# A change to a kernel

A Trainium2 kernel in raw Bass. Each change is traced through the code before it is run; then its result is given, and at the end why.

## The inputs

The reference program's inputs, by name, type and shape:

~~~text
x: float32 [12500, 128]
src: int32 [200000]
dst: int32 [200000]
edge_attr_4: float32 [200000, 4]
edge_weight: float32 [200000]
node_vec1: float32 [12500, 1]
L0_gnn_sc_ws: float32 [32, 32]
L0_gnn_sc_wv: float32 [32, 32]
L0_gnn_lin1_ws: float32 [32, 32]
L0_gnn_lin1_wv: float32 [32, 32]
L0_gnn_fc_w1: float32 [8, 64]
L0_gnn_fc_w2: float32 [64, 64]
L0_gnn_fc_w3: float32 [64, 128]
L0_gnn_lin2_ws: float32 [64, 32]
L0_gnn_lin2_wv: float32 [64, 32]
L0_gnn_alpha_w: float32 [64, 1]
~~~

## The kernel

This version passes the check below. Parts that the changes do not touch are left out, as marked.

~~~python
from contextlib import ExitStack
from dataclasses import dataclass
import numpy as np
import concourse.bass as bass
from concourse import mybir
F32 = mybir.dt.float32
I32 = mybir.dt.int32
ALU = mybir.AluOpType
ACT = mybir.ActivationFunctionType
AX_X = mybir.AxisListType.X
P = 128
NODES, DIM = 12500, 128
EDGES = 200000
MUL, RBF, HID = 32, 8, 64
CUTOFF = 6.0
EPS = 1e-5
TILES = 6
GROUP = TILES * P
SLOTS = 4
QUAD = SLOTS * GROUP
ITERS = EDGES // QUAD
assert EDGES - ITERS * QUAD <= GROUP
SEGS = 16
SEG = QUAD // SEGS
UNIT = 2 * SEG
UNITS = QUAD // (2 * UNIT)
EDGES_PAD = (ITERS + 2) * QUAD
GROUPS = (ITERS + 1) * SLOTS
OFFSET = [u * GROUP for u in range(SLOTS)]
PAIRS = TILES // 2
META = 5 * TILES
HALVES = 2
NEAR = P // HALVES
HALF_GROUP = GROUP // HALVES
assert HALF_GROUP == UNIT == PAIRS * P
NO_NODE = 1 << 20
RING = 3
NBLK = -(-NODES // P)
NB = 4
STEPS = NBLK // NB
REST = NBLK - STEPS * NB
REST_ROWS = [min(P, NODES - (STEPS * NB + j) * P) for j in range(REST)]
MSG = 8 * MUL
assert REST == 2 and NB == 4
assert STEPS % RING == 0 and (ITERS - 2 - STEPS) % RING == 0 and NB == 2 * REST
COUNT, COLS = MSG, MSG + 1
ALPHA, L2 = 0, 1 + DIM
EARLY = 22
EARLY0 = 42
PLAIN = EARLY0 - 3 - STEPS
TAIL = NBLK - EARLY * NB
PAIR = 2
assert EARLY0 % RING == 0 and PLAIN % RING == 0 and (EARLY - 1) % RING == 0
assert EARLY0 + EARLY == ITERS - 1 and TAIL == 2 * NB + REST
LAST_ROWS = 112
assert PAIRS * LAST_ROWS >= EDGES - ITERS * QUAD and EDGES - ITERS * QUAD <= HALF_GROUP
WINDOW_STEPS = (9, 14, 19)
WIDEST_STEP = 20
SPAN = 4 * CUTOFF
TINY = 2e-5 / SPAN
FAR = 65536.0 / SPAN
ROUND = 1.5 * 2 ** 23
TURN = float(np.nextafter(np.float32(2 * np.pi), np.float32(0)))
@dataclass(frozen=True)
class Turn:
    i: object
    phase: int
    full: object
    def ahead(self, k):
        steps = self.phase + k
        return Turn(self.i + k, steps % RING, self.full + steps // RING)
def turn_of(i):
    return Turn(i, i % RING, i // RING)
def turn_in(t, first, k):
    start = turn_of(first)
    return Turn(RING * t + first, start.phase, t + start.full).ahead(k)
def at_least(eng, sem, value):
    if not isinstance(value, int) or value > 0:
        eng.wait_ge(sem, value)
def gnn_kernel(nc, x, src, dst, sh, dist, node_vec, sc_ws, sc_wv, lin1_ws, lin1_wv,
               fc_w1, fc_w2, fc_w3, lin2_ws, lin2_wv, alpha_w, out):
    lin_table = nc.dram_tensor("lin_table", [NODES, DIM], F32, kind="Internal").ap()
    near_table = nc.dram_tensor("near_table", [GROUPS * P], F32, kind="Internal").ap()
    skip_table = nc.dram_tensor("skip_table", [NODES, DIM], F32, kind="Internal").ap()
    key_table = nc.dram_tensor("key_table", [GROUPS * GROUP], F32, kind="Internal").ap()
    def node_rows(table, step):
        return table[bass.ds(step * (NB * P), NB * P), :].rearrange("(b p) d -> p b d", p=P)
    def rest_rows(table, j):
        lo = (STEPS * NB + j) * P
        return table[lo:lo + REST_ROWS[j], :]
    def group_blocks():
        return [(b, min(P, GROUPS - b * P)) for b in range(-(-GROUPS // P))]
    GB = len(group_blocks())
    def padded(b):
        return (b * P + group_blocks()[b][1]) * GROUP > EDGES
    def window_steps(b):
        return sum(8 if padded(k) else 7 for k in range(b))
    def blocks(n):
        return NB if n < STEPS else REST
    def edges(i):
        return bass.ds(i * QUAD, QUAD)
    def src_rows(i):
        return src[edges(i)].rearrange("(u h p j) -> p (u h) j", u=SLOTS, h=HALVES, j=PAIRS)
    def by_halves(ap):
        return ap.rearrange("p u (h j) -> p (u h) j", h=HALVES)
    with ExitStack() as top:
        def sb(name, shape, dt=F32, ctx=top):
            return ctx.enter_context(nc.sbuf_tensor(name, shape, dt))
        agg = sb("agg", [P, (NBLK + 1) * COLS])
        ident = sb("ident", [P, P])
        iota1 = sb("iota1", [P, P])
        w1 = sb("w1", [P, SEGS // 2, P])
        w2 = sb("w2", [P, P])
        w3 = sb("w3", [P, 2, P])
        w_sc = sb("w_sc", [P, DIM])
        w_lin2 = sb("w_lin2", [P, 2, L2])
        row_scale = sb("row_scale", [P, NBLK])
        minus_mean = sb("minus_mean", [P, NBLK])
        per_turn = sb("per_turn", [P, 1])
        attr_lin2 = sb("attr_lin2", [P, NBLK])
        dst_f = sb("dst_f", [P, GB, GROUP])
        mean_all = sb("mean_all", [P, NBLK, 2])
        win_lo = sb("win_lo", [P, GB])
        win_hi = sb("win_hi", [P, GB])
        least = sb("least", [P, GB])
        near0 = sb("near0", [P, GB, HALVES])
        near_end = sb("near_end", [P, 1])
        near_at = sb("near_at", [P, 1])
# ... lines 129 to 133 left out
        passes_i = sb("passes_i", [1, 1], I32)
        src_ix = sb("src_ix", [P, RING, SLOTS, TILES], I32)
        OB = 3
        lin_out = sb("lin_out", [P, OB, NB, DIM])
        lin_stored = [top.enter_context(nc.semaphore(f"lin_stored{b}")) for b in range(OB)]
        with ExitStack() as st:
            def s1(name, shape, dt=F32):
                return sb(name, shape, dt, st)
            def sem(name):
                return st.enter_context(nc.semaphore(name))
            XB, HB = 6, 3
# ... lines 145 to 182 left out
            psT = st.enter_context(nc.psum_tensor("psT", [P, 2, NB * P], F32))
            psN = st.enter_context(nc.psum_tensor("psN", [P, 2, NB, DIM], F32))
            psW = st.enter_context(nc.psum_tensor("psW", [P, 512], F32))
            psA = st.enter_context(nc.psum_tensor("psA", [P, 512], F32))
# ... lines 187 to 204 left out
            AGG = (NBLK + 1) * COLS
            PIECES = STEPS - 3
            WEIGHT_STEPS = STEPS - 5
            PAIRS_1 = -(-(STEPS + 1) // 2)
            def pair_cols(m):
                return slice(2 * m * NB, min(2 * (m + 1) * NB, NBLK))
            def first_block(eng, k):
                eng.dma_start(xq[:, 0, k], x[k * P:(k + 1) * P, :]).then_inc(first_block_in[k], 16)
            with nc.Block() as block:
                @block.sync
                def _(sp):
                    def load_x(n):
                        if n < STEPS:
                            sp.dma_start(xq[:, n % XB], node_rows(x, n)).then_inc(x_in[n % XB], 16)
                        else:
                            for r in range(REST):
                                sp.dma_start(xq[0:REST_ROWS[r], n % XB, r], rest_rows(x, r)).then_inc(x_in[n % XB], 16)
                    def store(n):
                        sp.wait_ge(evacuated, n + 1)
                        if n < STEPS:
                            sp.dma_start(node_rows(lin_table, n), lin_out[:, n % OB]).then_inc(lin_stored[n % OB], 16)
                        else:
                            sp.dma_start(rest_rows(lin_table, 0), lin_out[0:REST_ROWS[0], n % OB, 0]).then_inc(lin_stored[n % OB], 16)
                    def weights():
# ... lines 229 to 231 left out
                        for half in range(2):
                            rows = slice(half * HID, (half + 1) * HID)
                            yield w2[rows, rows], fc_w2
                            yield w3[rows, half, :], fc_w3
                        yield w_sc_m[0:MUL, 0:MUL], sc_ws
                        yield w_lin2_m[0:HID, 0, 1:1 + MUL], lin2_ws
# ... lines 238 to 244 left out
                    def load_weights(n):
                        for tile, rows in parts[len(parts) * n // WEIGHT_STEPS:len(parts) * (n + 1) // WEIGHT_STEPS]:
                            sp.dma_start(tile, rows).then_inc(w_edges_in, 16)
# ... lines 248 to 275 left out
                    def normalize(n):
                        pool.wait_ge(mean_ready, n + 1)
                        at_least(pool, transposed, n - 1)
                        k = blocks(n)
                        mean = mean_all[:, n * NB:n * NB + k, 0].unsqueeze(2).to_broadcast([P, k, DIM])
                        pool.tensor_tensor(h[:, n % 2, 0:k, :], xq[:, n % XB, 0:k, :], mean, ALU.subtract).then_inc(h_ready, 1)
# ... lines 282 to 301 left out
                    def sqrt(m):
                        act.wait_ge(mean_ready, min(2 * m + 2, STEPS + 1))
                        cols = pair_cols(m)
                        act.activation(std[:, cols], mean_all[:, cols, 1], ACT.Sqrt, bias=eps[:, 0:1]).then_inc(std_ready, 1)
                    def copy_hT(n):
                        if n <= STEPS:
                            act.wait_ge(transposed, n + 1)
                            if n >= HB:
                                act.wait_ge(lin_done, n - HB + 1)
                            act.activation(hT[:, n % HB, 0:blocks(n) * P], psT[:, n % 2, 0:blocks(n) * P], ACT.Relu).then_inc(hT_ready, 1)
                    def evacuate(n):
                        act.wait_ge(lin_done, n + 1)
                        act.wait_ge(scale_set, n // 2 + 1)
                        at_least(act, lin_stored[n % OB], 16 * (n // OB))
                        for k in range(blocks(n)):
                            blk = n * NB + k
                            last = act.activation(lin_out[:, n % OB, k, :], psN[:, n % 2, k, :], ACT.Copy, scale=row_scale[:, blk:blk + 1])
                        last.then_inc(evacuated, 1)
# ... lines 320 to 342 left out
                    def turn(n):
                        if n <= STEPS:
                            pe.wait_ge(h_ready, n + 1)
                            at_least(pe, hT_ready, n - 1)
                            for k in range(blocks(n)):
                                last = pe.transpose(psT[:, n % 2, k * P:(k + 1) * P], h[:, n % 2, k, :], ident[:])
                            last.then_inc(transposed, 1)
                    def product(n):
                        pe.wait_ge(hT_ready, n + 1)
                        at_least(pe, evacuated, n - 1)
                        for k in range(blocks(n)):
                            last = pe.matmul(psN[:, n % 2, k, :], hT[:, n % HB, k * P:(k + 1) * P], w_lin1[:], start=True, stop=True)
                        last.then_inc(lin_done, 1)
                    def spread_windows():
                        pe.wait_ge(filled, 3)
                        pe.wait_ge(diag_ready, GB)
                        for b, n in group_blocks():
                            last = pe.matmul(psW[:, b * P:b * P + n], ones[0:n, :], base_diag[0:n, b, 0:n], start=True, stop=True)
                        last.then_inc(spread, 1)
                        pe.wait_ge(place_step, 1)
                        pe.wait_ge(attr_ready, 2)
                        for k in range(2):
                            last = pe.matmul(psA[0:1, k * P:(k + 1) * P], widest[:, k:k + 1], ident[:], start=True, stop=True)
                        last.then_inc(span_row, 1)
                    def spread_turns():
                        pe.wait_ge(place_step, 14)
                        pe.matmul(psA[:, 2 * P:2 * P + 1], ones[0:1, :], turns_needed[:, 0:1], start=True, stop=True).then_inc(turns_spread, 1)
# ... lines 370 to 381 left out
                def _(dve):
                    def stats(n):
                        if n > 0:
                            dve.wait_ge(x_in[n % XB], 16 * (len(range(n % XB or XB, n, XB)) + (1 if n < STEPS else REST)))
                        at_least(dve, mean_ready, n - XB + 1)
                        for k in range(blocks(n)):
                            if n == 0:
                                dve.wait_ge(first_block_in[k], 16)
                            last = dve.bn_stats(bn[:, n % XB, k, :], xq[:, n % XB, k, :])
                        last.then_inc(bn_done, 1)
                    def means(n):
                        dve.wait_ge(bn_done, n + 1)
                        for k in range(blocks(n)):
                            last = dve.bn_aggr(mean_all[:, n * NB + k, :], bn[:, n % XB, k, :])
                        last.then_inc(mean_ready, 1)
                    def factor(m):
                        dve.wait_ge(std_ready, m + 1)
                        dve.reciprocal(rstd[:, pair_cols(m)], std[:, pair_cols(m)]).then_inc(rstd_ready, 1)
                    def scale(m):
                        dve.wait_ge(rstd_ready, m + 1)
                        dve.tensor_tensor(row_scale[:, pair_cols(m)], rstd[:, pair_cols(m)], attr_lin[:, pair_cols(m)], ALU.mult).then_inc(scale_set, 1)
# ... lines 403 to 406 left out
                        def halves(rows):
                            return rows.rearrange("p (h e) -> p h e", h=HALVES)
# ... lines 409 to 425 left out
                    def widest_span():
                        dve.wait_ge(win_step, window_steps(GB))
                        dve.tensor_reduce(widest[:, 0:1], near_span[:], AX_X, ALU.max).then_inc(near_step, 1)
                        dve.wait_ge(near_step, 1)
                        dve.tensor_reduce(widest[:, 1:2], span[:], AX_X, ALU.max).then_inc(place_step, 1)
                        dve.memset(win_at[:], float(-P)).then_inc(place_step, 1)
# ... lines 432 to 466 left out
                    def near_turns():
                        dve.wait_ge(turns_spread, 1)
                        dve.tensor_scalar(near_end[:], psA[:, 2 * P:2 * P + 1], float(NEAR), None, ALU.mult).then_inc(place_step, 1)
                        dve.tensor_scalar(near_at[:], psA[:, 2 * P:2 * P + 1], -1.0, float(NEAR), ALU.add, ALU.mult).then_inc(place_step, 1)
                    for w in (w_lin1, w_sc_m, w1, w2, w_lin2_m, w3):
                        dve.memset(w[:], 0.0).then_inc(weights_zeroed, 1)
                    stats(0)
# ... lines 474 to 516 left out
                    dve.tensor_scalar(w1[:], w1[:], per_harmonic[:, 0:1], float(-CUTOFF / (SPAN * np.pi)), ALU.mult, ALU.mult).then_inc(const_step, 1)
                    dve.tensor_scalar(w3[:], w3[:], float(HID ** -0.5), None, ALU.mult).then_inc(const_step, 1)
        passes = nc.values_load(passes_i[0:1, 0:1], min_val=1, max_val=-(-NODES // NEAR) * NBLK + 1)
        with ExitStack() as st:
            def s2(name, shape, dt=F32):
                return sb(name, shape, dt, st)
            sems = []
            def sem(name):
                sems.append(st.enter_context(nc.semaphore(name)))
                return sems[-1]
            key_all = s2("key_all", [P, 2, GROUP])
            w_sb = key_all
            assert GB == 3
            harm = s2("harm", [P, RING, SLOTS, 4 * TILES])
            key_of = s2("key_of", [P, RING, SLOTS, TILES])
            near_at_node = s2("near_at_node", [P, RING, SLOTS])
            lin_g = s2("lin_g", [P, SLOTS * TILES, DIM])
            dist_in = s2("dist_in", [P, RING, SEG])
            far = s2("far", [P, SEG])
# ... lines 536 to 551 left out
            h2 = s2("h2", [P, 2, UNIT])
            onehot = s2("onehot", [P, SLOTS, TILES, NEAR])
            lin_sh = s2("lin_sh", [P, TILES, 3, MUL])
            dot = s2("dot", [P, 2, TILES, MUL])
            lin_sh0 = s2("lin_sh0", [P, 2, TILES, DIM])
            w_s = s2("w_s", [P, TILES, MUL])
            msg = s2("msg", [P, 2, TILES, MSG + 1])
            early_l2 = s2("early_l2", [P, NB // PAIR, PAIR, L2])
            early_pre = s2("early_pre", [P, NB])
# ... lines 561 to 566 left out
            ps_skip = st.enter_context(nc.psum_tensor("ps_skip", [P, NB * P], F32))
            ps_early = ps_skip[:, 0:PAIR * L2].rearrange("p (b c) -> p b c", c=L2)
            ps_h1 = st.enter_context(nc.psum_tensor("ps_h1", [P, 512], F32))
            ps_h2 = st.enter_context(nc.psum_tensor("ps_h2", [P, 512], F32))
            ps_w = st.enter_context(nc.psum_tensor("ps_w", [P, 8 * P], F32))
            ps_near = st.enter_context(nc.psum_tensor("ps_near", [P, 512], F32))
            ps_sums = st.enter_context(nc.psum_tensor("ps_sums", [P, 512], F32))
            ps_meta = st.enter_context(nc.psum_tensor("ps_meta", [P, 512], F32))
            ps_k, ps_quot = ps_meta[:, SLOTS * META:SLOTS * META + SEG], ps_meta[:, 512 - SEG:]
            assert SLOTS * META + 2 * SEG <= 512
            def last_group(i):
                return isinstance(i, int) and i == ITERS
            def sums_bank(i):
                return ps_h1 if last_group(i) else ps_sums
            def ps_nodes(i):
                return sums_bank(i)[:, 0:COLS]
# ... lines 583 to 601 left out
            w_ready, w_copied, w_read = sem("w_ready"), sem("w_copied"), sem("w_read")
# ... lines 603 to 612 left out
            def w_part(u, i):
                return w_sb[:, u % 2, :].rearrange("p (t w c) -> p t w c", t=TILES, c=MUL)[:, :, i, :]
            def held(i):
                return slice(0, TILES, HALVES) if isinstance(i, int) and i == ITERS else slice(0, TILES)
            def landed(s, u):
                if isinstance(s.i, int) and s.i == ITERS:
                    return 16 * (TILES * ITERS + PAIRS)
                return 16 * (TILES * RING * s.full + TILES * (s.phase + 1))
            def wait_rows(eng, s, u):
                eng.wait_ge(gathered[u], landed(s, u))
            def slot_tiles(s, u):
                return lin_g[:, u * TILES:(u + 1) * TILES]
            def loads(s):
                return 16 * (s.full + 1)
            def src_loads(s):
                return 16 * (s.full + (1 if s.phase else 0))
            def ps_slot(u):
                return ps_meta[:, u * META:(u + 1) * META]
            def ps_key(u):
                return ps_slot(u)[:, 4 * TILES:]
            def harm_col(t):
                return 4 * (t % HALVES * PAIRS + t // HALVES)
            def sh_vec(u):
                in_psum = ps_slot(u)[:, 0:4 * TILES].rearrange("p (t m) -> p t m", m=4)
                return in_psum[:, :, 1:4].unsqueeze(3).to_broadcast([P, TILES, 3, MUL])
            def lin_s(s, u):
                return slot_tiles(s, u)[:, :, 0:MUL]
            def lin_v(s, u):
                return slot_tiles(s, u)[:, :, MUL:].rearrange("p t (m c) -> p t m c", m=3)
            REST_X = 16 * REST
            SKIP_STORES = 16 * (REST + STEPS)
            def skip_rows(i):
                return [(b, REST_ROWS[b]) for b in range(REST)] if isinstance(i, int) else [(b, P) for b in range(NB)]
            def skip_block(i, b):
                return STEPS * NB + b if isinstance(i, int) else i * NB + (b - NB)
            KEY_STEPS = HALVES
            NEAR_FIRST, NEAR_PER = GB + 3, 2
            NEAR_STEPS = [NEAR_FIRST + NEAR_PER * (b + 1) for b in range(GB)]
            def early_block(n, b):
                return agg[:, bass.ds((n * NB + b) * COLS, COLS)]
            def early_pairs(n, k):
                return n * (NB // PAIR) + k
            def message(u):
                m = msg[:, u % 2]
                vec = m[:, :, 2 * MUL:MSG].rearrange("p t (m o c) -> p t m o c", m=3, o=2)
                return m[:, :, 0:MUL], m[:, :, MUL:2 * MUL], vec[:, :, :, 0, :], vec[:, :, :, 1, :]
            def spread_m(ap):
                return ap.unsqueeze(2).to_broadcast([P, TILES, 3, MUL])
            assert [s.num for s in sems] == list(range(sems[0].num, sems[0].num + len(sems)))
            with nc.Fori(0, passes):
                nc.sync.sem_clear(range(sems[0].num, sems[0].num + len(sems)))
                nc.all_engine_barrier()
                with nc.Block() as block:
                    @block.sync
                    def _(sp):
                        def load_src(s):
                            sp.dma_start(by_halves(src_ix[:, s.phase]), src_rows(s.i)).then_inc(src_in[s.phase], 16)
                        def load_harm(s):
                            sp.dma_start(harm[:, s.phase].rearrange("p u (h k) -> p (u h) k", h=HALVES),
                                         sh[edges(s.i), :].rearrange("(u h p j) m -> p (u h) (j m)", u=SLOTS, h=HALVES, j=PAIRS)).then_inc(harm_in[s.phase], 16)
                        def load_key(s):
                            sp.dma_start(key_of[:, s.phase], key_table[edges(s.i)].rearrange("(u p t) -> p u t", u=SLOTS, t=TILES)).then_inc(key_in[s.phase], 16)
                        def load_near(s):
                            sp.dma_start(near_at_node[:, s.phase], near_table[bass.ds(s.i * (SLOTS * P), SLOTS * P)].rearrange("(u p) -> p u", p=P),
                                         allow_slow_non_contiguous=True).then_inc(near_in[s.phase], 16)
                        def load_dist(s):
                            part = dist[edges(s.i)].rearrange("(s c) -> s c", c=SEG)
                            sp.dma_start(dist_in[:, s.phase], part.unsqueeze(1).to_broadcast([SEGS, RBF, SEG])).then_inc(dist_landed[s.phase], 16)
                        def load_rest():
                            for b, rows in skip_rows(0):
                                sp.dma_start(x_in[0:rows, b], rest_rows(x, b)).then_inc(x_landed, 16)
                        def load_step(n):
                            sp.dma_start(x_in[:], node_rows(x, n)).then_inc(x_landed, 16)
                        def store_skip(i):
                            sp.wait_ge(skip_ready, i + 1)
                            if isinstance(i, int):
                                for b, rows in skip_rows(0):
                                    sp.dma_start(rest_rows(skip_table, b), x_in[0:rows, b]).then_inc(rows_stored, 16)
                            else:
                                sp.dma_start(node_rows(skip_table, i - 1), x_in[:]).then_inc(rows_stored, 16)
                        def load_early(s):
                            n = s.i - EARLY0
                            sp.wait_ge(rows_stored, SKIP_STORES + (0 if isinstance(n, int) and n == 0 else 16 * (n - 1)))
                            sp.dma_start(early_rows[s.phase], node_rows(skip_table, n)).then_inc(early_in[s.phase], 16)
                        def store_early(s):
                            n = s.i - EARLY0
                            sp.wait_ge(early_ready, early_pairs(n, NB // PAIR))
                            sp.dma_start(node_rows(out, n), early_rows[s.phase]).then_inc(rows_stored, 16)
# ... lines 701 to 704 left out
                        def store_keys(b):
                            n = group_blocks()[b][1]
                            sp.wait_ge(near_step, NEAR_STEPS[b])
                            sp.dma_start(near_table[b * P * P:(b * P + n) * P].rearrange("(g e) -> g e", e=P), near_key[0:n, b, :]).then_inc(near_out, 16)
                            sp.wait_ge(key_step, KEY_STEPS * (b + 1))
                            sp.dma_start(key_table[b * P * GROUP:(b * P + n) * GROUP].rearrange("(g e) -> g e", e=GROUP),
                                         key_all[0:n, b % 2, :]).then_inc(key_out[b], 16)
# ... lines 712 to 740 left out
                                store_skip(s.i)
                            if store:
                                store_early(s.ahead(-1))
                        body(turn_of(0), share=True)
                        with sp.Fori(0, STEPS // RING) as t:
                            for k in range(RING):
                                body(turn_in(t, 1, k), share=True)
                        with sp.Fori(0, PLAIN // RING) as t:
                            for k in range(RING):
                                body(turn_in(t, 1 + STEPS, k))
                        for i in range(1 + STEPS + PLAIN, EARLY0):
                            body(turn_of(i))
                        body(turn_of(EARLY0), early=True)
                        with sp.Fori(0, (EARLY - 1) // RING) as t:
                            for k in range(RING):
                                body(turn_in(t, EARLY0 + 1, k), early=True, store=True)
                        store_early(turn_of(EARLY0 + EARLY - 1))
                        sp.wait_ge(gathered[0], landed(turn_of(ITERS), 0))
                        sp.wait_ge(gathered[SLOTS - 1], landed(turn_of(ITERS - 1), SLOTS - 1))
                        sp.wait_ge(src_in[0], src_loads(turn_of(RING * (ITERS // RING))))
                        load_src(turn_of(0))
                        for c in range(RING):
                            last = turn_of(ITERS - (ITERS - c) % RING)
                            sp.wait_ge(src_in[c], src_loads(last) + (0 if c else 16))
                            sp.wait_ge(key_in[c], loads(last))
                            sp.wait_ge(harm_in[c], loads(last))
                            sp.wait_ge(near_in[c], loads(last))
                            sp.wait_ge(dist_landed[c], loads(turn_of(ITERS + 1 - (ITERS + 1 - c) % RING)))
                        sp.wait_ge(x_landed, REST_X + 16 * STEPS)
                        for c in range(RING):
                            sp.wait_ge(early_in[c], 16 * len(range(c, EARLY, RING)))
                        sp.wait_ge(rows_stored, SKIP_STORES + 16 * EARLY)
                    @block.gpsimd
                    def _(pool):
                        def gather(s, u, first=False):
                            if not first:
                                if u == 0:
                                    pool.wait_ge(src_in[s.phase], src_loads(s))
                                pool.wait_ge(near_ready, s.i * SLOTS + u - SLOTS + 1)
                                pool.nop(nofuse=True)
                            rows = slice(0, LAST_ROWS if isinstance(s.i, int) and s.i == ITERS else P)
                            tiles = range(TILES)[held(s.i)]
                            for k, t in enumerate(tiles):
                                if not first and k == 2:
                                    pool.wait_ge(h2_done, s.i * SLOTS + u)
                                    pool.nop(nofuse=True)
                                if not first and k == 4:
                                    pool.wait_ge(sums_ready, s.i * SLOTS + u - SLOTS + 1)
                                    pool.nop(nofuse=True)
                                col = t % HALVES * PAIRS + t // HALVES
                                pool.indirect_dma_start(
                                    slot_tiles(s, u)[rows, t, :], None, lin_table,
                                    bass.IndirectOffsetOnAxis(ap=src_ix[rows, s.phase, u, col:col + 1], axis=0)).then_inc(gathered[u], 16)
                        for b in range(OB):
                            pool.wait_ge(lin_stored[b], 16 * (len(range(b, STEPS, OB)) + (REST if b == STEPS % OB else 0)))
                        for u in range(SLOTS):
                            gather(turn_of(0), u, first=True)
                        with pool.Fori(0, (ITERS - 2) // RING) as t:
                            for k in range(RING):
                                for u in range(SLOTS):
                                    gather(turn_in(t, 1, k), u)
                        for u in range(SLOTS):
                            gather(turn_of(ITERS - 1), u)
                        gather(turn_of(ITERS), 0)
                        for u in range(SLOTS):
                            pool.wait_ge(gathered[u], landed(turn_of(ITERS if u == 0 else ITERS - 1), u))
                        pool.dma_reset()
                    @block.tensor
                    def _(pe):
                        def layer1(i, k):
                            i, k = i + k // UNITS, k % UNITS
                            if k == 0:
                                pe.wait_ge(rbf_ready, i + 1)
                            at_least(pe, h1_ready, i * UNITS + k)
                            rows = slice(k * 4 * RBF, (k + 1) * 4 * RBF)
                            for part in range(2):
                                mm = pe.matmul(ps_h1[:, part * SEG:(part + 1) * SEG], w1[rows, 2 * k + part, :], rbf[rows, :],
                                               start=True, stop=True)
                            mm.then_inc(h1_done, 1)
                        def layer2(i, k, first=False):
                            i, k = i + k // UNITS, k % UNITS
                            if first:
                                pe.wait_ge(h1_ready, k + 1)
                            at_least(pe, h2_ready, i * UNITS + k)
                            pe.matmul(ps_h2[:, 0:UNIT], w2[:], h1[:, k % 2, :], start=True, stop=True).then_inc(h2_done, 1)
                        def layer3(i, u):
                            i, u = i + u // SLOTS, u % SLOTS
                            if isinstance(i, int) and (i == ITERS or (i == 0 and u == 0)):
                                pe.wait_ge(h2_ready, i * UNITS + u + 1)
                            at_least(pe, w_copied, i * SLOTS + u)
                            cols = h2[:, u % 2, :].rearrange("p (c j) -> p j c", j=PAIRS)
                            for j in range(PAIRS):
                                mm = pe.matmul(ps_w[:, 2 * j * P:(2 * j + 2) * P], cols[:, j, :], w3[:], start=True, stop=True)
                            mm.then_inc(w_ready, 1)
                        def near_layer(i, u):
                            n = i * SLOTS + u
                            pe.wait_ge(msg_ready, n + 1)
                            if isinstance(i, int) and i == ITERS:
                                pe.wait_ge(near_copied, n)
                            for j in range(PAIRS):
                                for half in range(1 if isinstance(i, int) and i == ITERS else HALVES):
                                    t = j * HALVES + half
                                    mm = pe.matmul(ps_near[half * NEAR:(half + 1) * NEAR, 0:MSG + 1], onehot[:, u, t, :], msg[:, u % 2, t, :],
                                                   start=(j == 0), stop=(j == PAIRS - 1))
                            mm.then_inc(near_ready, 1)
                        def segment_sum(i, u):
                            n = i * SLOTS + u
                            pe.wait_ge(near_copied, n + 1)
                            if not last_group(i):
                                pe.wait_ge(agg_ready, n + 1)
                            pe.matmul(ps_nodes(i), far_hot[:, u, :], near_sums[:, u % 2, :], start=True, stop=True).then_inc(sums_ready, 1)
                        def turn_early(n, k):
                            if isinstance(n, int) and n == 0 and k == 0:
                                pe.wait_ge(skip_ready, STEPS + 1)
                            else:
                                pe.wait_ge(early_kept, early_pairs(n, k))
                            for b in range(PAIR):
                                for c in range(2):
                                    mm = pe.transpose(ps_skip[:, (2 * b + c) * P:(2 * b + c + 1) * P], early_block(n, PAIR * k + b)[:, c * P:(c + 1) * P], ident[:])
                            mm.then_inc(early_turned, 1)
                        def apply_early(n, k):
                            pe.wait_ge(early_copied, early_pairs(n, k) + 1)
                            for b in range(PAIR):
                                for c in range(2):
                                    mm = pe.matmul(ps_early[:, b, :], sumT[:, (2 * b + c) * P:(2 * b + c + 1) * P], w_lin2[:, c, :], start=(c == 0), stop=(c == 1))
                            mm.then_inc(early_done, 1)
                        def turn_rows(i):
                            pe.wait_ge(centered, i + 1)
                            at_least(pe, skip_ready, i)
                            for b, rows in skip_rows(i):
                                mm = pe.transpose(ps_skip[:, b * P:b * P + rows], rows_in[0:rows, b, :], ident[0:rows, 0:rows])
                            mm.then_inc(rows_turned, 1)
                        def skip_layer(i):
                            pe.wait_ge(hT_ready, i + 1)
                            for b, rows in skip_rows(i):
                                mm = pe.matmul(ps_skip[0:rows, b * P:(b + 1) * P], hT_in[:, b * P:b * P + rows], w_sc[:], start=True, stop=True)
                            mm.then_inc(sc_done, 1)
                        layer1(0, 0)
                        layer1(0, 1)
                        layer2(0, 0, first=True)
                        layer1(0, 2)
                        layer2(0, 1, first=True)
                        layer3(0, 0)
                        def body(i, share=False, early=False, finish=False, last=False):
                            for u in range(SLOTS):
                                if share and u == 1:
                                    turn_rows(i)
                                if not last or u + 3 <= SLOTS:
                                    layer1(i, u + 3)
                                if not last or u + 2 <= SLOTS:
                                    layer2(i, u + 2)
                                layer3(i, u + 1)
                                if u > 0:
                                    segment_sum(i, u - 1)
                                elif not isinstance(i, int) or i > 0:
                                    segment_sum(i - 1, SLOTS - 1)
                                near_layer(i, u)
                                if share and u == 1:
                                    skip_layer(i)
                                if finish and u == 0:
                                    apply_early(i - 1 - EARLY0, 1)
                                if early and u == 1:
                                    turn_early(i - EARLY0, 0)
                                if early and u == 2:
                                    apply_early(i - EARLY0, 0)
                                if early and u == 3:
                                    turn_early(i - EARLY0, 1)
                        body(0, share=True)
                        with pe.Fori(1, STEPS + 1) as i:
                            body(i, share=True)
                        with pe.Fori(STEPS + 1, EARLY0) as i:
                            body(i)
                        for i in range(EARLY0, EARLY0 + EARLY):
                            body(i, early=True, finish=i > EARLY0)
                        body(ITERS - 1, finish=True, last=True)
                        segment_sum(ITERS - 1, SLOTS - 1)
                        near_layer(ITERS, 0)
                        segment_sum(ITERS, 0)
                    @block.scalar
                    def _(act):
                        def distances(s):
                            act.wait_ge(dist_landed[s.phase], loads(s))
                            at_least(act, quot_ready, s.i)
                            act.activation(far[:], dist_in[:, s.phase], ACT.Abs, scale=float(1 / SPAN)).then_inc(far_step, 1)
                        def sines(i):
                            act.wait_ge(frac_ready, i + 1)
                            act.activation(frac[:], frac[:], ACT.Sin, scale=TURN).then_inc(sine_ready, 1)
                            act.wait_ge(sine_ready, i + 1)
                            act.activation(frac[:, 1, :], frac[:, 1, :], ACT.Square).then_inc(square_ready, 1)
                        def silu1(i, k):
                            i, k = i + k // UNITS, k % UNITS
                            act.wait_ge(h1_done, i * UNITS + k + 1)
                            act.activation(h1[:, k % 2, :], ps_h1[:, 0:UNIT], ACT.Silu,
                                           scale=float(RBF ** -0.5)).then_inc(h1_ready, 1)
                        def silu2(i, k):
                            i, k = i + k // UNITS, k % UNITS
                            act.wait_ge(h2_done, i * UNITS + k + 1)
                            act.activation(h2[:, k % 2, :], ps_h2[:, 0:UNIT], ACT.Silu,
                                           scale=float(HID ** -0.5)).then_inc(h2_ready, 1)
                        def scale_lin(s, u):
                            s, u = s.ahead(u // SLOTS), u % SLOTS
                            n = s.i * SLOTS + u
                            wait_rows(act, s, u)
                            if u == 0:
                                act.wait_ge(harm_in[s.phase], loads(s))
                            at_least(act, w_read, n - 1)
                            for j in range(TILES)[held(s.i)]:
                                last = act.activation(lin_sh0[:, u % 2, j, :], slot_tiles(s, u)[:, j, :], ACT.Copy,
                                                      scale=harm[:, s.phase, u, harm_col(j):harm_col(j) + 1])
                            last.then_inc(lin_sh0_ready, 1)
                        def copy_w(i, u):
                            i, u = i + u // SLOTS, u % SLOTS
                            n = i * SLOTS + u
                            act.wait_ge(w_ready, n + 1)
                            at_least(act, w_read, n - 1)
                            act.activation(w_sb[:, u % 2, :], ps_w[:, 0:TILES * P], ACT.Copy).then_inc(w_copied, 1)
                        def copy_near(i, u):
                            n = i * SLOTS + u
                            act.wait_ge(near_ready, n + 1)
                            act.activation(near_sums[:, u % 2, :], ps_near[:, 0:MSG + 1], ACT.Copy).then_inc(near_copied, 1)
                        def center(i):
                            act.wait_ge(x_landed, REST_X + 16 * i)
                            for b, rows in skip_rows(i):
                                last = act.activation(rows_in[0:rows, b, :], x_in[0:rows, b, :], ACT.Relu, bias=minus_mean[0:rows, bass.ds(skip_block(i, b), 1)])
                            last.then_inc(centered, 1)
                        def copy_rows(i):
                            act.wait_ge(rows_turned, i + 1)
                            blk, rows = skip_rows(i)[-1]
                            act.activation(hT_in[:, 0:blk * P + rows], ps_skip[:, 0:blk * P + rows], ACT.Copy).then_inc(hT_ready, 1)
                        def scale_sc(i):
                            act.wait_ge(sc_done, i + 1)
                            for b, rows in skip_rows(i):
                                last = act.activation(ps_skip[0:rows, b * P:(b + 1) * P], ps_skip[0:rows, b * P:(b + 1) * P], ACT.Copy,
                                                      scale=row_scale[0:rows, bass.ds(skip_block(i, b), 1)])
                            last.then_inc(sc_scaled, 1)
                        def copy_early(n, k):
                            act.wait_ge(early_turned, early_pairs(n, k) + 1)
                            act.activation(sumT[:], ps_skip[:], ACT.Copy).then_inc(early_copied, 1)
                        def keep_early(n, k):
                            act.wait_ge(early_done, early_pairs(n, k) + 1)
                            if not isinstance(n, int) or n > 0:
                                act.wait_ge(early_ready, early_pairs(n, k) - 1)
                            act.activation(early_l2[:, k], ps_early, ACT.Copy).then_inc(early_kept, 1)
                        def early_tanh(n, k):
                            cols = slice(PAIR * k, PAIR * (k + 1))
                            act.wait_ge(early_pre_ready, early_pairs(n, k) + 1)
                            act.activation(early_alpha[:, cols], early_pre[:, cols], ACT.Tanh).then_inc(early_alpha_ready, 1)
# ... lines 988 to 1051 left out
                    def _(dve):
# ... lines 1053 to 1094 left out
                        def quotient(s):
                            i = s.i
                            at_least(dve, rbf_ready, i)
                            dve.wait_ge(far_step, 2 * i + 2)
                            dve.wait_ge(frac_ready, i + 1)
                            dve.reciprocal(ps_quot, far[:]).then_inc(recip_done, 1)
                            dve.wait_ge(recip_done, i + 1)
                            dve.scalar_tensor_tensor(out=ps_quot, in0=dist_in[:, s.phase], scalar=CUTOFF, in1=ps_quot,
                                                     op0=ALU.is_le, op1=ALU.mult).then_inc(quot_ready, 1)
# ... lines 1104 to 1121 left out
                        def basis(i):
                            dve.wait_ge(square_ready, i + 1)
                            dve.wait_ge(quot_ready, i + 1)
                            dve.scalar_tensor_tensor(out=ps_quot, in0=frac[:, 1, :], scalar=-1.0, in1=ps_quot,
                                                     op0=ALU.add, op1=ALU.mult).then_inc(cut_ready, 1)
                            at_least(dve, h1_done, i * UNITS)
                            dve.wait_ge(cut_ready, i + 1)
                            dve.tensor_tensor(rbf[:], frac[:, 0, :], ps_quot, ALU.mult).then_inc(rbf_ready, 1)
                        def products(s, u):
                            s, u = s.ahead(u // SLOTS), u % SLOTS
                            i = s.i
                            if u == 0:
                                dve.wait_ge(harm_in[s.phase], loads(s))
                                dve.wait_ge(key_in[s.phase], loads(s))
                                dve.wait_ge(near_in[s.phase], loads(s))
                            dve.tensor_copy(ps_slot(u)[:, 0:4 * TILES].rearrange("p (j h m) -> p j h m", j=PAIRS, h=HALVES),
                                            harm[:, s.phase, u].rearrange("p (h j m) -> p j h m", h=HALVES, j=PAIRS)).then_inc(harm_ready, 1)
                            dve.tensor_copy(ps_key(u), key_of[:, s.phase, u]).then_inc(meta_ready, 1)
# ... lines 1140 to 1143 left out
                        def columns(s, u):
# ... lines 1145 to 1154 left out
                            dve.wait_ge(meta_ready, n + 1)
                            dve.tensor_tensor(onehot[:, u, h], iota1[:, 0:NEAR].unsqueeze(1).to_broadcast([P, TILES, NEAR])[:, h],
                                              ps_key(u).unsqueeze(2).to_broadcast([P, TILES, NEAR])[:, h], ALU.is_equal)
                            dve.wait_ge(lin_sh_ready, n + 1)
                            dve.tensor_reduce(dot[:, u % 2, h], lin_sh[:, h].rearrange("p t m c -> p t c m"), AX_X, ALU.add).then_inc(dot_ready, 1)
# ... lines 1160 to 1180 left out
                        def early_scales(n):
                            counts = agg[:, bass.ds(n * (NB * COLS), NB * COLS)].rearrange("p (b c) -> p b c", c=COLS)[:, :, COUNT]
                            dve.tensor_scalar(early_count[:], counts, 1.0, None, ALU.max).then_inc(early_step, 1)
                            dve.wait_ge(early_step, n * 3 + 1)
                            dve.reciprocal(early_inv[:], early_count[:]).then_inc(early_step, 1)
                            dve.wait_ge(early_step, n * 3 + 2)
                            dve.tensor_tensor(early_scale[:], early_inv[:], attr_lin2[:, bass.ds(n * NB, NB)], ALU.mult).then_inc(early_step, 1)
                        def early_alphas(n, k):
                            cols = slice(PAIR * k, PAIR * (k + 1))
                            dve.wait_ge(early_kept, early_pairs(n, k) + 1)
                            if k == 0:
                                dve.wait_ge(early_step, n * 3 + 3)
                            dve.tensor_tensor(early_pre[:, cols], early_l2[:, k, :, ALPHA], early_scale[:, cols], ALU.mult).then_inc(early_pre_ready, 1)
# ... lines 1194 to 1206 left out
                        def skip_sum(i):
                            dve.wait_ge(sc_scaled, i + 1)
                            for b, rows in skip_rows(i) if isinstance(i, int) else ():
                                last = dve.tensor_tensor(x_in[0:rows, b, :], ps_skip[0:rows, b * P:(b + 1) * P], x_in[0:rows, b, :], ALU.add)
                            if not isinstance(i, int):
                                last = dve.tensor_tensor(x_in[:].rearrange("p b d -> p (b d)"), ps_skip[:], x_in[:].rearrange("p b d -> p (b d)"), ALU.add)
                            last.then_inc(skip_ready, 1)
                        def accumulate(i, u):
                            n = i * SLOTS + u
                            g = i * SLOTS + OFFSET[u] // GROUP
                            blk = dve.value_load(blk_i[0:1, bass.ds(g, 1)], min_val=0, max_val=NBLK - 1)
                            dve.wait_ge(sums_ready, n + 1)
                            dve.wait_ge(agg_ready, n + 1)
                            for k, (part, added) in enumerate(((at_lo, lo_added), (at_hi, agg_ready))):
                                rows = agg[:, bass.ds(blk * COLS + k * COLS, COLS)]
                                dve.scalar_tensor_tensor(out=rows, in0=ps_nodes(i), scalar=part[:, bass.ds(g, 1)],
                                                         in1=rows, op0=ALU.mult, op1=ALU.add).then_inc(added, 1)
# ... lines 1224 to 1281 left out
        with ExitStack() as st:
            def s3(name, shape, dt=F32):
                return sb(name, shape, dt, st)
            def sem(name):
                return st.enter_context(nc.semaphore(name))
# ... lines 1287 to 1296 left out
            ps_pair = st.enter_context(nc.psum_tensor("ps_pair", [P, PAIRS_3, 512], F32))
# ... lines 1298 to 1302 left out
            def l2_of(k):
                return ps_pair[:, k, 0:PAIR * L2].rearrange("p (b c) -> p b c", c=L2)
            def rows_of(blk):
                return REST_ROWS[blk - 2 * NB] if blk >= 2 * NB else P
            with nc.Block() as block:
                @block.sync
                def _(sp):
                    for j in range(2):
                        sp.dma_start(result[:, j * NB:(j + 1) * NB, :], node_rows(skip_table, EARLY + j)).then_inc(rows_back, 16)
                    for j in range(REST):
                        sp.dma_start(result[0:REST_ROWS[j], 2 * NB + j, :], rest_rows(skip_table, j)).then_inc(rows_back, 16)
                    for j in range(2):
                        sp.wait_ge(block_ready, (j + 1) * NB // PAIR)
                        sp.dma_start(node_rows(out, EARLY + j), result[:, j * NB:(j + 1) * NB, :]).then_inc(out_stored, 16)
                    sp.wait_ge(block_ready, PAIRS_3)
                    sp.dma_start(rest_rows(out, 1), result[0:REST_ROWS[1], 2 * NB + 1, :]).then_inc(out_stored, 16)
                    sp.wait_ge(out_stored, 16 * (2 + REST))
                @block.tensor
                def _(pe):
                    for k in range(PAIRS_3):
                        for b in range(PAIR):
                            for c in range(2):
                                mm = pe.transpose(ps_pair[:, k, (2 * b + c) * P:(2 * b + c + 1) * P], whole[:, PAIR * k + b, c * P:(c + 1) * P], ident[:])
                        mm.then_inc(pair_turned, 1)
                    for k in range(PAIRS_3):
                        pe.wait_ge(copied_by_dve if k % 2 else copied_by_act, k // 2 + 1)
                        for b in range(PAIR):
                            for c in range(2):
                                mm = pe.matmul(l2_of(k)[:, b, :], turned[:, k, (2 * b + c) * P:(2 * b + c + 1) * P], w_lin2[:, c, :], start=(c == 0), stop=(c == 1))
                        mm.then_inc(pair_done, 1)
                @block.vector
                def _(dve):
                    def pair_cols(k):
                        return slice(PAIR * k, PAIR * (k + 1))
                    def copy_turned(k):
                        dve.wait_ge(pair_turned, k + 1)
                        dve.tensor_copy(turned[:, k, :], ps_pair[:, k, :]).then_inc(copied_by_dve, 1)
                    def alphas(k):
                        dve.wait_ge(pair_done, k + 1)
                        dve.tensor_tensor(pre[:, pair_cols(k)], l2_of(k)[:, :, ALPHA], scale[:, pair_cols(k)], ALU.mult).then_inc(pre_ready, 1)
                    def add_rows(k):
                        dve.wait_ge(alpha_ready, k + 1)
                        dve.tensor_tensor(gain[:, pair_cols(k)], alpha[:, pair_cols(k)], scale[:, pair_cols(k)], ALU.mult).then_inc(gain_ready, 1)
                        dve.wait_ge(gain_ready, k + 1)
                        for b in range(PAIR):
                            blk = PAIR * k + b
                            rows = slice(0, rows_of(blk))
                            last = dve.scalar_tensor_tensor(out=result[rows, blk, :], in0=l2_of(k)[rows, b, 1:], scalar=gain[rows, blk:blk + 1],
                                                            in1=result[rows, blk, :], op0=ALU.mult, op1=ALU.add)
                        last.then_inc(block_ready, 1)
# ... lines 1353 to 1367 left out
                def _(act):
                    for k in range(0, PAIRS_3, 2):
                        act.wait_ge(pair_turned, k + 1)
                        act.activation(turned[:, k, :], ps_pair[:, k, :], ACT.Copy).then_inc(copied_by_act, 1)
                    for k in range(PAIRS_3):
                        cols = slice(PAIR * k, PAIR * (k + 1))
                        act.wait_ge(pre_ready, k + 1)
                        act.activation(alpha[:, cols], pre[:, cols], ACT.Tanh).then_inc(alpha_ready, 1)
                    act.wait_ge(block_ready, PAIRS_3)
                    act.dma_start(rest_rows(out, 0), result[0:REST_ROWS[0], 2 * NB, :]).then_inc(out_stored, 16)
def kernel(x, src, dst, edge_attr_4, edge_weight, node_vec1, L0_gnn_sc_ws, L0_gnn_sc_wv, L0_gnn_lin1_ws, L0_gnn_lin1_wv,
# ... lines 1379 to 1381 left out
    def padded(a, n, fill):
        a = np.ascontiguousarray(a)
        return np.concatenate([a, np.full((n - a.shape[0],) + a.shape[1:], fill, a.dtype)])
# ... lines 1385 to 1393 left out
    for name, a in inputs.items():
        arrays[f"in_{name}"] = np.ascontiguousarray(a)
        args.append(nc.dram_tensor(f"in_{name}", arrays[f"in_{name}"].shape, mybir.dt.from_np(arrays[f"in_{name}"].dtype),
                                   kind="ExternalInput").ap())
    args.append(nc.dram_tensor("out_dram", (NODES, DIM), F32, kind="ExternalOutput").ap())
# ... lines 1399 to 1401 left out
~~~

## The check

Each version is built for the chip and then run in the instruction-level simulator with its race detector on. The run must end, and the outputs must be finite and agree with the reference within bounds. A version can fail by a data race, a semaphore race, a deadlock, NaN or inf, wrong values, a read of memory that it has not written, or a refusal by the build. The simulator fills memory that was never written with NaN and refuses most reads of bytes that still belong to an earlier tile. The race detector takes semaphore waits and drains, with what follows from them, as order. Queue order serves between TensorE's matmuls and transposes, except in the row-tile case below; on another engine it does not order a compute instruction's write after an earlier compute instruction's read, whatever the distance. It also counts as data races, when nothing orders them, two engines on one PSUM bank and 32-partition quadrant, reads included; two matmuls from different row tiles of one tiling mode into one bank and quadrant; and two Pool instructions in which different Q7 cores both read or both write the same 16 partitions, the cores being counted from each operand's start partition. A wait on an engine's compute instruction covers its earlier compute instructions. Most reads of SBUF or PSUM bytes last written under another tensor's name are refused, padding included.

## Change 1, to the kernel above

~~~diff
--- before.py
+++ after.py
@@ -35,6 +35,7 @@
 assert HALF_GROUP == UNIT == PAIRS * P
 NO_NODE = 1 << 20
 RING = 3
+WARM = 2
 NBLK = -(-NODES // P)
 NB = 4
 STEPS = NBLK // NB
@@ -828,6 +829,8 @@
                             if isinstance(i, int) and (i == ITERS or (i == 0 and u == 0)):
                                 pe.wait_ge(h2_ready, i * UNITS + u + 1)
                             at_least(pe, w_copied, i * SLOTS + u)
+                            for _ in range(WARM):
+                                pe.matmul(ps_w[:, TILES * P:], w2[:], w3[:], start=True, stop=True)
                             cols = h2[:, u % 2, :].rearrange("p (c j) -> p j c", j=PAIRS)
                             for j in range(PAIRS):
                                 mm = pe.matmul(ps_w[:, 2 * j * P:(2 * j + 2) * P], cols[:, j, :], w3[:], start=True, stop=True)
~~~

### Trace

1. The diff, in order.
   - Hunk 1 adds the module constant `WARM = 2`. It touches no memory and no semaphore.
   - Hunk 2, in `layer3`, adds two matmuls after `at_least(pe, w_copied, i * SLOTS + u)`. They write `ps_w[:, TILES * P:]`, with stationary operand `w2[:]`, moving operand `w3[:]`, `start=True, stop=True` and no increment.

2. Shapes and legality. `ps_w` is `[P, 8 * P]` fp32: 1024 columns, 4096 bytes, two 2 KiB banks. `TILES * P` is 768, so the output is columns 768 to 1023, 256 columns at bytes 3072 to 4095, all inside the second bank. `w2` is `[P, P]`, so K = 128 and M = 128. `w3` is `[P, 2, P]`, 256 moving columns, matching the output. The kept matmul passes the same `w3[:]` against a 256-column slice. The output is fp32 in PSUM and both inputs are in SBUF. The shapes agree and the output stays in one bank.

3. Are the operands written by then? `w2` and `w3` are zeroed whole by `dve.memset(w[:], 0.0)`, filled by the `weights()` loads, and `w3` is scaled in the first stage, whose Block ends before the pass loop. Both live in `top`, so their names stay valid. No printed line of the pass loop writes either. Before the first added matmul, `layer2(0, 0, first=True)` has already read `w2`; the first kept matmul of the same call reads `w3`. Every element is finite, zero blocks included.

4. Can the new write meet a ScalarE read of the bank? `copy_w` reads `ps_w[:, 0:TILES * P]`, columns 0 to 767, so it does touch the second bank (512 to 767) on all quadrants. The collision rule is per bank and quadrant, so disjoint columns would not help. The order by semaphores, with n = 4i + u:
   - n = 0: no wait on `w_copied`, and no copy has run in this pass. The preceding pass is cut off by the Block's end and `nc.all_engine_barrier()`.
   - n = 1: PE waits for `w_copied` 1, the completion of copy 0, then issues the added matmuls.
   - n = 402 (i = 100, u = 2): PE waits for 402, so copies 0 to 401 are done.
   - Last, `layer3(ITERS - 1, 4)` becomes i = ITERS = 65, u = 0, n = 260. It waits for `h2_ready` 261 and `w_copied` 260.

5. Correction to the middle trip: ITERS is 200000 // 3072 = 65, so i = 100 does not exist. Taking i = 30, u = 2 gives n = 122 and a wait for 122. In the other direction, copy n waits for `w_ready` n + 1. That increment sits on the j = 2 matmul, which follows both added ones on the PE queue. The Trainium skill's TensorE page states that matmuls start and complete in program order, so copy n begins after both have landed. The bank is ordered both ways.

6. Can `start=True` damage a sum? It clears the written-bits of the second bank on all four quadrants. The real matmuls write 0 to 255, 256 to 511 and 512 to 767, each with `start=True, stop=True`; no accumulation is open in either bank. By the skill's PSUM page the clear leaves data intact. In any case j = 2 is issued later and overwrites its own columns. No partial sum can be lost.

7. PE against PE. The two added matmuls write the same columns, and j = 2 shares their bank. All have K = 128 from partition 0, one row tile, so queue order serves. `layer1` uses 32-row slices (`rows` of 4 * RBF), yet writes `ps_h1`, another bank. `near_layer` splits columns and writes `ps_near`.

8. Does the added work steal a wait? For n = 0 and n = 260 the `h2_ready` wait now precedes the added matmuls; the matmuls reading `h2` follow on the same in-order queue, so they remain behind it. For other n, `h2` is ordered by `layer2`'s `at_least(pe, h2_ready, ...)`, which is unchanged. No count of `w_ready`, `w_copied` or any other semaphore moves, and no new wait can form a cycle.

9. Does anyone use columns 768 to 1023? Among printed lines only `layer3` and `copy_w` name `ps_w`; `ps_quot` and `ps_k` lie in `ps_meta`, `ps_early` in `ps_skip`, and the last sums in `ps_h1`. Left-out lines could alias that tail, but nothing printed shows it.

10. Weighing. No fault was found. The added matmuls discard their result and seem meant to keep the array busy; the real output is still computed in full. The riskiest access is the write into the bank `copy_w` reads, closed by `at_least(pe, w_copied, i * SLOTS + u)` placed before it. The forecast is a pass.

Verdict before the run: it passes the check (chance of passing: 95 in 100).

### Result

The version passed the check. It also gave the right result on a Trainium2 chip.

## Why change 1 passed

A near version failed with a data race:

~~~text
PsumBankConflict: PSUM bank conflict (core 0): Activation READ(ps_w) and the earlier PE WRITE(ps_w) both use PSUM bank 4, partitions 0-31, and nothing orders them: the earlier instruction is PE instruction #215 and engine Activation is only synchronized with PE instructions through #214.
Prior Instruction I-2391 :  PE Matmult out=[dt.float32@ps_w_set+768:[[1024, 128], [1, 256]]] in=[dt.float32@w3_set:[[256, 128], [1, 256]], dt.float32@w2_set:[[128, 128], [1, 128]]] start_tensor_calc=True stop_tensor_calc=True tile_size=(128, 128) tile_position=(0, 0) 
[cut]
~~~

From that version to this one:

~~~diff
--- before.py
+++ after.py
@@ -36,4 +36,5 @@
 NO_NODE = 1 << 20
 RING = 3
+WARM = 2
 NBLK = -(-NODES // P)
 NB = 4
@@ -829,11 +830,10 @@
                                 pe.wait_ge(h2_ready, i * UNITS + u + 1)
                             at_least(pe, w_copied, i * SLOTS + u)
+                            for _ in range(WARM):
+                                pe.matmul(ps_w[:, TILES * P:], w2[:], w3[:], start=True, stop=True)
                             cols = h2[:, u % 2, :].rearrange("p (c j) -> p j c", j=PAIRS)
                             for j in range(PAIRS):
                                 mm = pe.matmul(ps_w[:, 2 * j * P:(2 * j + 2) * P], cols[:, j, :], w3[:], start=True, stop=True)
                             mm.then_inc(w_ready, 1)
-                        def keep_busy(n):
-                            for _ in range(n):
-                                pe.matmul(ps_w[:, TILES * P:], w2[:], w3[:], start=True, stop=True)
                         def near_layer(i, u):
                             n = i * SLOTS + u
@@ -889,5 +889,4 @@
                                 if share and u == 1:
                                     turn_rows(i)
-                                keep_busy(1)
                                 if not last or u + 3 <= SLOTS:
                                     layer1(i, u + 3)
@@ -895,10 +894,8 @@
                                     layer2(i, u + 2)
                                 layer3(i, u + 1)
-                                keep_busy(1)
                                 if u > 0:
                                     segment_sum(i, u - 1)
                                 elif not isinstance(i, int) or i > 0:
                                     segment_sum(i - 1, SLOTS - 1)
-                                keep_busy(1)
                                 near_layer(i, u)
                                 if share and u == 1:
~~~

The riskiest point is the second bank of `ps_w`. The added matmuls write columns 768 to 1023, while `copy_w` reads columns 0 to 767, so both use that bank (columns 512 to 1023). The rule comes from the PSUM skill page and from the check: two engines on one bank and quadrant must be ordered, even on disjoint columns.

Two lines give the order. `at_least(pe, w_copied, i * SLOTS + u)` stands before the added matmuls, so copies 0 to n-1 are complete. `mm.then_inc(w_ready, 1)` sits on the last kept matmul, after the added ones on the TensorE queue, where matmuls complete in order. `copy_w` waits for that increment, so it starts after them.

The near version issued the same write through `keep_busy`, outside this bracket: after the `w_ready` increment, with no wait of its own. The message fits: Activation's read of `ps_w` was synchronized with PE only through #214, while #215 wrote `ps_w_set+768`. Likely #214 carries the `w_ready` increment and #215 is the `keep_busy(1)` issued right after a `layer3` call, either the one after `layer3(i, u + 1)` or the one opening the first body after `layer3(0, 0)`. The message does not name the call.

The trace in hindsight. The forecast was right. Step 4 decided it for copies before the write, and step 5 for the copy after it.

Step 4 is false at "n = 402 (i = 100, u = 2)": ITERS is 200000 // 3072 = 65, so the largest n is 4 * 65 = 260. Step 5 corrects this with n = 122 = 4 * 30 + 2. The remaining counts, `h2_ready` 261 and `w_copied` 260 for the last call, hold.

Step 9 left open whether left-out lines use columns 768 to 1023. The result settles that no such use broke this version in the simulator, and the output on the chip was right.

To carry over. When discarded matmuls are added to keep TensorE busy, check that they lie between the wait for the other engine's last read of that PSUM bank and the increment that releases its next read, since disjoint columns of one bank still conflict.
